# A change to a kernel

A Trainium2 kernel in Tile. Each change is traced through the code before it is run; then its result is given, and at the end why.

## The inputs

The reference program's inputs, by name, type and shape:

~~~text
L0_attn_hidden_states: float32 [1, 2048, 1024]
L0_attn_wq: float32 [1024, 1024]
L0_attn_bq: float32 [1024]
L0_attn_wk: float32 [1024, 1024]
L0_attn_bk: float32 [1024]
L0_attn_wv: float32 [1024, 1024]
L0_attn_bv: float32 [1024]
L0_attn_wl: float32 [1024, 1024]
L0_attn_bl: float32 [1024]
L0_ffn_w1: float32 [2752, 1024]
L0_ffn_w2: float32 [2752, 1024]
L0_ffn_w3: float32 [1024, 2752]
~~~

## The kernel

This version passes the check below.

~~~python
import math
from contextlib import ExitStack
import numpy as np
import concourse.bass as bass
import concourse.tile as tile
from concourse import mybir
from concourse.bass import ts
from concourse.masks import make_identity
from concourse._compat import with_exitstack
FP = mybir.dt.float32
AF = mybir.ActivationFunctionType
ALU = mybir.AluOpType
AX = mybir.AxisListType
PSUM = bass.MemoryType.PSUM
P = 128
S = 2048
E = 1024
NH = 32
D = 32
F = 2752
EPS = 1e-5
BLOCK = 64
KC = E // P
NT = S // P
NFULL = F // P
HALF = F - NFULL * P
TB = 512
NTB = S // TB
GROUPS = [list(range(g, min(g + 4, NFULL + 1))) for g in range(0, NFULL + 1, 4)]
BIG = float(2.0**100)
NF4_CODE = np.array(
    [-1.0, -0.6961928009986877, -0.5250730514526367, -0.39491748809814453,
     -0.28444138169288635, -0.18477343022823334, -0.09105003625154495, 0.0,
     0.07958029955625534, 0.16093020141124725, 0.24611230194568634,
     0.33791524171829224, 0.44070982933044434, 0.5626170039176941,
     0.7229568362236023, 1.0],
    dtype=np.float32,
)
NF4_BOUNDS = (NF4_CODE[:-1] + NF4_CODE[1:]) * np.float32(0.5)
NNEG = 7
@with_exitstack
def preln_block_kernel(
    ctx: ExitStack,
    tc: tile.TileContext,
    x: bass.AP,
    wqT: bass.AP,
    wkT: bass.AP,
    wvT: bass.AP,
    qb: bass.AP,
    kb: bass.AP,
    vb: bass.AP,
    w1: bass.AP,
    w2: bass.AP,
    w3: bass.AP,
    out: bass.AP,
):
    nc = tc.nc
    xf = x.flatten_outer_dims()
    of = out.flatten_outer_dims()
    const = ctx.enter_context(tc.tile_pool(name="const", bufs=1))
    ident = const.tile([P, P], FP, name="ident")
    make_identity(nc, ident)
    eps = const.tile([P, 1], FP, name="eps")
    nc.gpsimd.memset(eps, EPS)
    mhalf = const.tile([P, 1], FP, name="mhalf")
    nc.gpsimd.memset(mhalf, -0.5)
    edge = const.tile([P, 15], FP, name="edge")
    for i, b in enumerate(NF4_BOUNDS):
        e = np.nextafter(b, np.float32(1)) if i < NNEG else b
        nc.gpsimd.memset(edge[:, i : i + 1], -float(e) * BIG)
    x1d = [tc.dram_tile([P, E], FP, name=f"x1d{i}") for i in range(NT)]
    xTd = [tc.dram_tile([P, KC, TB], FP, name=f"xTd{t}") for t in range(NTB)]
    wd = {}
    dqp = ctx.enter_context(tc.tile_pool(name="dq", bufs=2))
    fs = ctx.enter_context(tc.tile_pool(name="fs", bufs=2))
    pools = {}
    def mean_var(pool, src, dst):
        st = pool.tile([P, 2, 6], FP, tag="st", name="st")
        for j in range(2):
            nc.vector.bn_stats(st[:, j, :], src[:, ts(j, 512)])
        nc.vector.bn_aggr(dst, st.rearrange("p a b -> p (a b)"))
    def inv_std(dst, var):
        nc.gpsimd.tensor_tensor(dst, var, eps, ALU.add)
        nc.gpsimd.tensor_tensor(dst, dst, mhalf, ALU.pow)
    jobs = []
    for g in GROUPS:
        for c in g:
            jobs += [("1", c), ("2", c)] if c < NFULL else [("12", c)]
        jobs += [("3", c) for c in g]
    def load_w(kind, c):
        h0, hn = c * P, min(P, F - c * P)
        t = dqp.tile([P, E], FP, tag="wn", name="wn")
        if kind == "3":
            nc.sync.dma_start(
                t[:, : KC * hn].rearrange("p (k h) -> p k h", h=hn),
                w3[:, h0 : h0 + hn].rearrange("(k p) h -> p k h", p=P),
            )
        elif kind == "12":
            nc.sync.dma_start(t[:hn, :], w1[h0 : h0 + hn, :])
            nc.sync.dma_start(t[hn : 2 * hn, :], w2[h0 : h0 + hn, :])
        else:
            nc.sync.dma_start(t, (w1 if kind == "1" else w2)[h0 : h0 + hn, :])
        return t
    def dequant(kind, c, wn):
        hn = min(P, F - c * P)
        n = KC * hn if kind == "3" else E
        nb = n // BLOCK
        v = wn[:, :n]
        v3 = v.rearrange("p (b e) -> p b e", e=BLOCK)
        am = fs.tile([P, 16], FP, tag="am", name="am")[:, :nb]
        rc = fs.tile([P, 16], FP, tag="rc", name="rc")[:, :nb]
        nc.vector.tensor_reduce(am, v3, AX.X, ALU.max, apply_absolute_value=True)
        nc.vector.scalar_tensor_tensor(rc, am, 0.0, am, ALU.is_equal, ALU.add)
        nc.vector.reciprocal(rc, rc)
        nc.vector.tensor_tensor(v3, v3, rc.unsqueeze(2).to_broadcast([P, nb, BLOCK]), ALU.mult)
        yield
        r = dqp.tile([P, E], FP, tag="r", name="r")[:, :n]
        for i in range(15):
            t = dqp.tile([P, E], FP, tag="sg", name="sg", bufs=3)[:, :n]
            nc.scalar.activation(t, v, AF.Identity, bias=edge[:, i : i + 1], scale=BIG)
            code = float(NF4_CODE[i + 1])
            if i == 0:
                nc.vector.tensor_scalar(r, t, code, -1.0, ALU.min, ALU.max)
            else:
                nc.vector.scalar_tensor_tensor(r, t, code, r, ALU.min, ALU.max)
            yield
        r3 = r.rearrange("p (b e) -> p b e", e=BLOCK)
        nc.vector.tensor_tensor(r3, r3, am.unsqueeze(2).to_broadcast([P, nb, BLOCK]), ALU.mult)
        yield
        q = hn if kind == "3" else P
        d = tc.dram_tile([q, KC, P], FP, name=f"wd{kind}_{c}")
        o = dqp.tile([P, KC, P], FP, tag="wo", name="wo")
        for half in range(2):
            pt = pools["psum"](half)
            for k in range(4):
                j = 4 * half + k
                nc.tensor.transpose(pt[:q, k, :], r[:, j * q : (j + 1) * q], ident)
            nc.scalar.copy(o[:q, ts(half, 4), :], pt[:q])
            yield
        nc.scalar.dma_start(d, o[:q])
        wd[kind, c] = d
    def background():
        ahead = load_w(*jobs[0])
        for n, (kind, c) in enumerate(jobs):
            wn = ahead
            if n + 1 < len(jobs):
                ahead = load_w(*jobs[n + 1])
            yield from dequant(kind, c, wn)
    bg = background()
    def advance(n):
        for _ in range(n):
            next(bg, None)
    def until(kind, c):
        while (kind, c) not in wd:
            next(bg)
    with ExitStack() as s1:
        wpool = s1.enter_context(tc.tile_pool(name="wqkv", bufs=1))
        work = s1.enter_context(tc.tile_pool(name="work", bufs=1))
        small = s1.enter_context(tc.tile_pool(name="small", bufs=2))
        ps_pj = s1.enter_context(tc.tile_pool(name="ps_pj", bufs=2, space=PSUM))
        ps_at = s1.enter_context(tc.tile_pool(name="ps_at", bufs=1, space=PSUM))
        def psum_w(half):
            if half == 0:
                pools["pt"] = ps_pj.tile([P, KC, P], FP, tag="pj", name="ptw")
            return pools["pt"][:, ts(half, 4), :]
        pools["psum"] = psum_w
        xt = {}
        def load_x(i):
            xt[i] = work.tile([P, E], FP, tag="x", name="xt", bufs=4)
            nc.sync.dma_start(xt[i], xf[ts(i, P), :])
        for i in range(2):
            load_x(i)
        biases = []
        for nm, b in (("qb", qb), ("kb", kb), ("vb", vb)):
            t = wpool.tile([P, 32], FP, tag=nm, name=nm)
            for g in range(4):
                nc.scalar.dma_start(t[g * 32 : (g + 1) * 32, :], b)
            biases.append(t)
        qb_sb, kb_sb, vb_sb = biases
        ws = []
        for nm, w in (("wq", wqT), ("wk", wkT), ("wv", wvT)):
            t = wpool.tile([P, KC, E], FP, tag=nm, name=nm)
            for k in range(KC):
                nc.sync.dma_start(t[:, k, :], w[ts(k, P), :])
            ws.append(t)
        wq_sb, wk_sb, wv_sb = ws
        def normed(src):
            mv = small.tile([P, 2], FP, tag="mv", name="mv")
            rs = small.tile([P, 1], FP, tag="rs", name="rs")
            mean_var(small, src, mv)
            inv_std(rs, mv[:, 1:2])
            xn = work.tile([P, E], FP, tag="xn", name="xn")
            nc.vector.tensor_scalar(xn, src, mv[:, 0:1], rs, ALU.subtract, ALU.mult)
            return xn
        def transposed(xn, tag, split=False):
            t = work.tile([P, KC, P], FP, tag=tag, name=tag, bufs=2)
            pt = ps_pj.tile([P, KC, P], FP, tag="pj", name="pt")
            for k in range(KC):
                nc.tensor.transpose(pt[:, k, :], xn[:, ts(k, P)], ident)
            nc.scalar.copy(t, pt)
            if not split:
                return t
            tV = work.tile([P, KC, P], FP, tag="xnV", name="xnV")
            nc.scalar.copy(
                tV.rearrange("p k (c m) -> p k c m", c=4),
                pt.rearrange("p k (m c) -> p k c m", c=4),
            )
            return t, tV
        def project(pj, lhsT, w, n):
            for k in range(KC):
                nc.tensor.matmul(
                    pj[:, ts(n, 512)],
                    lhsT[:, k, :],
                    w[:, k, ts(n, 512)],
                    start=(k == 0),
                    stop=(k == KC - 1),
                )
        def new_pj(nm):
            return ps_pj.tile([P, E], FP, tag="pj", name=nm)
        def qk_half(t, pj, n):
            nc.vector.transpose(
                t.rearrange("p s h -> p h s")[:, ts(n, 16), :],
                pj[:, ts(n, 512)].rearrange("p (h d) -> p h d", d=D),
            )
        def add_bias(t, b):
            nc.vector.tensor_tensor(t, t, b.unsqueeze(1).to_broadcast([P, 32, 32]), ALU.add)
        def scores(at, qd, kd, part):
            for s in range(16 * part, 16 * part + 16):
                c, s4 = s % 4, s // 4
                for g in range(4):
                    r = slice(g * 32, (g + 1) * 32)
                    nc.tensor.matmul(
                        at[c * 32 : (c + 1) * 32, g, s4 * 32 : (s4 + 1) * 32],
                        qd[r, s, :],
                        kd[r, s, :],
                        start=True,
                        stop=True,
                    )
        def softmax_T(at):
            sc = at[:, :, 0:256].rearrange("p g (s t) -> p g s t", t=NH)
            mx = small.tile([P, 4, 8], FP, tag="mx", name="mx")
            nc.vector.tensor_reduce(mx, sc, AX.X, ALU.max)
            pr = work.tile([P, 32, NH], FP, tag="pr", name="pr")
            nc.vector.tensor_tensor(
                pr.rearrange("p (g s) t -> p g s t", g=4),
                sc,
                mx.unsqueeze(3).to_broadcast([P, 4, 8, NH]),
                ALU.subtract,
            )
            nc.scalar.activation(pr, pr, AF.Exp, scale=1.0 / math.sqrt(D))
            sm = small.tile([P, 32], FP, tag="sm", name="sm")
            nc.vector.tensor_reduce(sm, pr, AX.X, ALU.add)
            nc.vector.reciprocal(sm, sm)
            nc.vector.tensor_tensor(pr, pr, sm.unsqueeze(2).to_broadcast([P, 32, NH]), ALU.mult)
            prT = work.tile([P, 32, NH], FP, tag="prT", name="prT")
            nc.vector.transpose(prT, pr)
            return prT
        def context(at, prT, vd, part):
            for s4 in range(4 * part, 4 * part + 4):
                for g in range(4):
                    m = 8 * g + s4
                    for c in range(4):
                        r = slice(c * 32, (c + 1) * 32)
                        nc.tensor.matmul(
                            at[g * 32 : (g + 1) * 32, c, s4 * 32 : (s4 + 1) * 32],
                            prT[r, m, :],
                            vd[r, m, :],
                            start=True,
                            stop=True,
                        )
        def residual(i, at):
            cx = work.tile([P, E], FP, tag="cx", name="cx")
            nc.vector.transpose(
                cx.rearrange("p (h d) -> p d h", d=D),
                at[:, :, 0:256].rearrange("p c (s d) -> p d s c", d=D),
            )
            x1 = work.tile([P, E], FP, tag="x1", name="x1", bufs=2)
            nc.vector.tensor_tensor(x1, xt.pop(i), cx, ALU.add)
            nc.sync.dma_start(x1d[i], x1)
            return x1
        def keep_T(i, xn):
            t = transposed(xn, "xT")
            nc.scalar.dma_start(xTd[i // 4][:, :, ts(i % 4, P)], t)
        xnT, xnV = transposed(normed(xt[0]), "xnT", split=True)
        prev = None
        for i in range(NT + 1):
            if i + 2 < NT:
                load_x(i + 2)
            go = i < NT
            if go:
                pq = new_pj("pq")
                project(pq, xnT, wq_sb, 0)
            if prev is not None:
                at = ps_at.tile([P, 4, 512], FP, tag="at", name="sc")
                scores(at, prev[0], prev[1], 0)
            if go:
                project(pq, xnT, wq_sb, 1)
            if prev is not None:
                scores(at, prev[0], prev[1], 1)
            if go:
                qd = work.tile([P, 32, NH], FP, tag="qd", name="qd")
                qk_half(qd, pq, 0)
                qk_half(qd, pq, 1)
                advance(5)
            if prev is not None:
                prT = softmax_T(at)
            if go:
                add_bias(qd, qb_sb)
                pk = new_pj("pk")
                project(pk, xnT, wk_sb, 0)
                advance(2)
                project(pk, xnT, wk_sb, 1)
                kd = work.tile([P, 32, NH], FP, tag="kd", name="kd")
                qk_half(kd, pk, 0)
                qk_half(kd, pk, 1)
                add_bias(kd, kb_sb)
                advance(4)
            if i + 1 < NT:
                xn = normed(xt[i + 1])
            if prev is not None:
                at = ps_at.tile([P, 4, 512], FP, tag="at", name="cx")
                context(at, prT, prev[2], 0)
            if go:
                pv = new_pj("pv")
                project(pv, xnV, wv_sb, 0)
            if prev is not None:
                context(at, prT, prev[2], 1)
                x1 = residual(i - 1, at)
            if go:
                advance(2)
                project(pv, xnV, wv_sb, 1)
                vd = work.tile([P, 32, D], FP, tag="vd", name="vd")
                nc.vector.transpose(
                    vd.rearrange("p m d -> p d m"), pv.rearrange("p (t d) -> p d t", d=D)
                )
                add_bias(vd, vb_sb)
            if i + 1 < NT:
                xnT, xnV = transposed(xn, "xnT", split=True)
            if prev is not None:
                keep_T(i - 1, normed(x1))
            advance(6)
            prev = (qd, kd, vd) if go else None
    big = ctx.enter_context(tc.tile_pool(name="big", bufs=1, reuse_waits="tile"))
    wT = ctx.enter_context(tc.tile_pool(name="wT", bufs=1, reuse_waits="tile"))
    hp = ctx.enter_context(tc.tile_pool(name="hp", bufs=2, reuse_waits="tile"))
    ps_gu = ctx.enter_context(tc.tile_pool(name="ps_gu", bufs=4, space=PSUM, reuse_waits="tile"))
    ps_tr = ctx.enter_context(tc.tile_pool(name="ps_tr", bufs=1, space=PSUM, reuse_waits="tile"))
    ps_po = ctx.enter_context(tc.tile_pool(name="ps_po", bufs=3, space=PSUM, reuse_waits="tile"))
    pools["psum"] = lambda half: ps_tr.tile([P, 4, P], FP, tag="tr", name="ptw")
    xT = []
    for tb in range(NTB):
        t = big.tile([P, KC, TB], FP, tag=f"xT{tb}", name=f"xT{tb}")
        nc.sync.dma_start(t, xTd[tb])
        xT.append(t)
    def load_wT(kind, c):
        until(kind, c)
        d = wd[kind, c]
        if kind == "3":
            t = wT.tile([P, E], FP, tag="w3T", name="w3T", bufs=6)
            src = d.rearrange("p k d -> p (k d)")
            if c == NFULL:
                for half in range(2):
                    nc.sync.dma_start(t[ts(half, HALF), :], src)
            else:
                nc.sync.dma_start(t, src)
        else:
            t = wT.tile([P, KC, P], FP, tag="w12T", name="w12T", bufs=4)
            nc.sync.dma_start(t, d)
        return t
    RATE = 0.72
    owed = 0.0
    def spent(us):
        nonlocal owed
        owed += us * RATE
        n = int(owed)
        owed -= n
        advance(n)
    def gate_up(pp, w, tb):
        for k in range(KC):
            nc.tensor.matmul(pp, w[:, k, :], xT[tb][:, k, :], start=(k == 0), stop=(k == KC - 1))
    def hidden(c, tbp):
        hs = []
        if c < NFULL:
            w1T, w2T = load_wT("1", c), load_wT("2", c)
            for tb in (2 * tbp, 2 * tbp + 1):
                pg = ps_gu.tile([P, TB], FP, tag="gu", name="pg")
                pu = ps_gu.tile([P, TB], FP, tag="gu", name="pu")
                gate_up(pg, w1T, tb)
                gate_up(pu, w2T, tb)
                si = hp.tile([P, TB], FP, tag="si", name="si")
                nc.scalar.activation(si, pg, AF.Silu)
                h = hp.tile([P, TB], FP, tag="h", name="h", bufs=10)
                nc.vector.tensor_tensor(h, si, pu, ALU.mult)
                hs.append(h)
                spent(13.7)
        else:
            w = load_wT("12", c)
            si = hp.tile([P, TB], FP, tag="si", name="si")
            h = hp.tile([P, TB], FP, tag="h", name="h", bufs=10)
            for j in range(2):
                pp = ps_gu.tile([P, TB], FP, tag="gu", name="pgu")
                gate_up(pp, w, 2 * tbp + j)
                r = ts(j, HALF)
                nc.scalar.activation(si[r, :], pp[:HALF, :], AF.Silu)
                nc.vector.tensor_tensor(h[r, :], si[r, :], pp[HALF:, :], ALU.mult)
            hs = [h, h]
        return hs
    def down(g, tbp, hs):
        w3T = {c: load_wT("3", c) for c in g}
        full = [c for c in g if c < NFULL]
        last = g is GROUPS[-1]
        for q in range(4):
            at = []
            for j in range(2):
                i = 8 * tbp + 4 * j + q
                a = hp.tile([P, E], FP, tag="acc", name="acc", bufs=4)
                nc.sync.dma_start(a, x1d[i])
                at.append((i, a))
            for n in range(2):
                pos = []
                for j in range(2):
                    po = ps_po.tile([P, 512], FP, tag="po", name="po")
                    for c in full:
                        nc.tensor.matmul(
                            po,
                            hs[c][j][:, ts(q, P)],
                            w3T[c][:, ts(n, 512)],
                            start=(c == g[0]),
                            stop=(c == g[-1]),
                        )
                    pos.append(po)
                if g[-1] == NFULL:
                    for j in range(2):
                        r = ts(j, HALF)
                        nc.tensor.matmul(
                            pos[j],
                            hs[NFULL][j][r, ts(q, P)],
                            w3T[NFULL][r, ts(n, 512)],
                            start=False,
                            stop=True,
                        )
                for j in range(2):
                    a = at[j][1][:, ts(n, 512)]
                    nc.vector.tensor_tensor(a, a, pos[j], ALU.add)
                spent(1.7 * len(full))
            for i, a in at:
                nc.sync.dma_start(of[ts(i, P), :] if last else x1d[i], a)
    late = None
    for g in GROUPS:
        for tbp in range(2):
            hs = {}
            for c in g:
                hs[c] = hidden(c, tbp)
                if late is not None:
                    down(*late)
                    late = None
            late = (g, tbp, hs)
    down(*late)
_OUTS = [((1, S, E), "float32")]
def kernel(**inputs):
    import numpy as _np
    import concourse.bacc as _bacc
    import concourse.tile as _tile
    from concourse import mybir as _mybir
    from concourse.bass_utils import run_bass_kernel_spmd as _run
    a = {k: _np.asarray(v) for k, v in inputs.items()}
    given = {
        "x": a["L0_attn_hidden_states"],
        "wqT": a["L0_attn_wq"].T,
        "wkT": a["L0_attn_wk"].T,
        "wvT": a["L0_attn_wv"].T,
        "qb": a["L0_attn_bq"].reshape(NH, D).T,
        "kb": a["L0_attn_bk"].reshape(NH, D).T,
        "vb": a["L0_attn_bv"].reshape(NH, D),
        "w1": a["L0_ffn_w1"],
        "w2": a["L0_ffn_w2"],
        "w3": a["L0_ffn_w3"],
    }
    nc = _bacc.Bacc("TRN2", target_bir_lowering=False, num_devices=1)
    arrays, args = {}, []
    for name, v in given.items():
        v = _np.ascontiguousarray(v)
        arrays[f"in_{name}_dram"] = v
        args.append(nc.dram_tensor(f"in_{name}_dram", v.shape, _mybir.dt.from_np(v.dtype), kind="ExternalInput").ap())
    for i, (shape, dtype) in enumerate(_OUTS):
        dt = _mybir.dt.from_np(_np.dtype(dtype))
        args.append(nc.dram_tensor(f"out_{i}_dram", shape, dt, kind="ExternalOutput").ap())
    with _tile.TileContext(nc) as tc:
        preln_block_kernel(tc, *args)
    r = _run(nc, [arrays], core_ids=[0])
    got = tuple(r.results[0][f"out_{i}_dram"] for i in range(len(_OUTS)))
    return got[0]
~~~

## The check

Each version is built for the chip and then run in the instruction-level simulator with its race detector on. The run must end, and the outputs must be finite and agree with the reference within bounds. A version can fail by a data race, a semaphore race, a deadlock, NaN or inf, wrong values, a read of memory that it has not written, or a refusal by the build. The simulator fills memory that was never written with NaN and refuses most reads of bytes that still belong to an earlier tile. Tile gives a tile its slot at its first write; tiles of one tag take their slots in the order in which the code first writes them, while other ready work may be reordered; a deadlock over slots is found when the kernel is built.

## Change 1, to the kernel above

~~~diff
--- before.py
+++ after.py
@@ -25,7 +25,9 @@
 NFULL = F // P
 HALF = F - NFULL * P
 TB = 512
-NTB = S // TB
+NTBP = S // (2 * TB)
+RATE = 0.78
+XOPS = ("B11", "B12", "B21", "B22", "T1", "T2", "T3", "T4")
 GROUPS = [list(range(g, min(g + 4, NFULL + 1))) for g in range(0, NFULL + 1, 4)]
 BIG = float(2.0**100)
 NF4_CODE = np.array(
@@ -69,11 +71,15 @@
         e = np.nextafter(b, np.float32(1)) if i < NNEG else b
         nc.gpsimd.memset(edge[:, i : i + 1], -float(e) * BIG)
     x1d = [tc.dram_tile([P, E], FP, name=f"x1d{i}") for i in range(NT)]
-    xTd = [tc.dram_tile([P, KC, TB], FP, name=f"xTd{t}") for t in range(NTB)]
+    xd = {
+        (op, t): tc.dram_tile([P, 4, TB], FP, name=f"xd{op}_{t}")
+        for op in XOPS
+        for t in range(NTBP)
+    }
     wd = {}
     dqp = ctx.enter_context(tc.tile_pool(name="dq", bufs=2))
     fs = ctx.enter_context(tc.tile_pool(name="fs", bufs=2))
-    pools = {}
+    hook = {}
     def mean_var(pool, src, dst):
         st = pool.tile([P, 2, 6], FP, tag="st", name="st")
         for j in range(2):
@@ -89,7 +95,7 @@
         jobs += [("3", c) for c in g]
     def load_w(kind, c):
         h0, hn = c * P, min(P, F - c * P)
-        t = dqp.tile([P, E], FP, tag="wn", name="wn")
+        t = dqp.tile([P, E], FP, tag="wn", name="wn", bufs=3)
         if kind == "3":
             nc.sync.dma_start(
                 t[:, : KC * hn].rearrange("p (k h) -> p k h", h=hn),
@@ -101,72 +107,98 @@
         else:
             nc.sync.dma_start(t, (w1 if kind == "1" else w2)[h0 : h0 + hn, :])
         return t
-    def dequant(kind, c, wn):
+    wops = {}
+    def finish(kind, c, v):
         hn = min(P, F - c * P)
-        n = KC * hn if kind == "3" else E
-        nb = n // BLOCK
-        v = wn[:, :n]
-        v3 = v.rearrange("p (b e) -> p b e", e=BLOCK)
-        am = fs.tile([P, 16], FP, tag="am", name="am")[:, :nb]
-        rc = fs.tile([P, 16], FP, tag="rc", name="rc")[:, :nb]
-        nc.vector.tensor_reduce(am, v3, AX.X, ALU.max, apply_absolute_value=True)
-        nc.vector.scalar_tensor_tensor(rc, am, 0.0, am, ALU.is_equal, ALU.add)
-        nc.vector.reciprocal(rc, rc)
-        nc.vector.tensor_tensor(v3, v3, rc.unsqueeze(2).to_broadcast([P, nb, BLOCK]), ALU.mult)
-        yield
-        r = dqp.tile([P, E], FP, tag="r", name="r")[:, :n]
-        for i in range(15):
-            t = dqp.tile([P, E], FP, tag="sg", name="sg", bufs=3)[:, :n]
-            nc.scalar.activation(t, v, AF.Identity, bias=edge[:, i : i + 1], scale=BIG)
-            code = float(NF4_CODE[i + 1])
-            if i == 0:
-                nc.vector.tensor_scalar(r, t, code, -1.0, ALU.min, ALU.max)
-            else:
-                nc.vector.scalar_tensor_tensor(r, t, code, r, ALU.min, ALU.max)
-            yield
-        r3 = r.rearrange("p (b e) -> p b e", e=BLOCK)
-        nc.vector.tensor_tensor(r3, r3, am.unsqueeze(2).to_broadcast([P, nb, BLOCK]), ALU.mult)
-        yield
         q = hn if kind == "3" else P
-        d = tc.dram_tile([q, KC, P], FP, name=f"wd{kind}_{c}")
-        o = dqp.tile([P, KC, P], FP, tag="wo", name="wo")
+        if kind != "2":
+            wops["t"] = dqp.tile([P, 8, 4, P], FP, tag="wop", name="wop", bufs=1)
+        o = wops["t"]
+        first = 2 if kind == "2" else 0
         for half in range(2):
-            pt = pools["psum"](half)
+            pt = hook["psum"](half)
             for k in range(4):
                 j = 4 * half + k
-                nc.tensor.transpose(pt[:q, k, :], r[:, j * q : (j + 1) * q], ident)
-            nc.scalar.copy(o[:q, ts(half, 4), :], pt[:q])
-            yield
-        nc.scalar.dma_start(d, o[:q])
+                nc.tensor.transpose(pt[:q, k, :], v[:, j * q : (j + 1) * q], ident)
+            nc.scalar.copy(o[:q, first + half], pt[:q])
+        if kind == "1":
+            return
+        if kind == "2":
+            a11, a12, a21, a22, s1, s2, s3, s4 = (o[:, n] for n in range(8))
+            nc.vector.tensor_tensor(s1, a21, a22, ALU.add)
+            nc.vector.tensor_tensor(s2, s1, a11, ALU.subtract)
+            nc.vector.tensor_tensor(s3, a11, a21, ALU.subtract)
+            nc.vector.tensor_tensor(s4, a12, s2, ALU.subtract)
+        n = 8 if kind == "2" else 2
+        d = tc.dram_tile([q, n, 4, P], FP, name=f"wd{kind}_{c}")
+        nc.sync.dma_start(d, o[:q, :n])
         wd[kind, c] = d
+    pending = []
+    def flush():
+        while pending:
+            finish(*pending.pop())
     def background():
         ahead = load_w(*jobs[0])
         for n, (kind, c) in enumerate(jobs):
             wn = ahead
             if n + 1 < len(jobs):
                 ahead = load_w(*jobs[n + 1])
-            yield from dequant(kind, c, wn)
+            w = KC * min(P, F - c * P) if kind == "3" else E
+            nb = w // BLOCK
+            v = wn[:, :w]
+            v3 = v.rearrange("p (b e) -> p b e", e=BLOCK)
+            am = fs.tile([P, 16], FP, tag="am", name="am")[:, :nb]
+            rc = fs.tile([P, 16], FP, tag="rc", name="rc")[:, :nb]
+            nc.vector.tensor_reduce(am, v3, AX.X, ALU.max, apply_absolute_value=True)
+            nc.vector.scalar_tensor_tensor(rc, am, 0.0, am, ALU.is_equal, ALU.add)
+            nc.vector.reciprocal(rc, rc)
+            nc.vector.tensor_tensor(v3, v3, rc.unsqueeze(2).to_broadcast([P, nb, BLOCK]), ALU.mult)
+            yield
+            r = dqp.tile([P, E], FP, tag="r", name="r", bufs=1)[:, :w]
+            for i in range(15):
+                t = dqp.tile([P, E], FP, tag="sg", name="sg")[:, :w]
+                nc.scalar.activation(t, v, AF.Identity, bias=edge[:, i : i + 1], scale=BIG)
+                code = float(NF4_CODE[i + 1])
+                if i == 0:
+                    nc.vector.tensor_scalar(r, t, code, -1.0, ALU.min, ALU.max)
+                else:
+                    nc.vector.scalar_tensor_tensor(r, t, code, r, ALU.min, ALU.max)
+                if i >= 5 and hook["free"]:
+                    flush()
+                yield
+            nc.vector.tensor_tensor(
+                v3,
+                r.rearrange("p (b e) -> p b e", e=BLOCK),
+                am.unsqueeze(2).to_broadcast([P, nb, BLOCK]),
+                ALU.mult,
+            )
+            pending.append((kind, c, v))
+            yield
     bg = background()
     def advance(n):
         for _ in range(n):
             next(bg, None)
     def until(kind, c):
         while (kind, c) not in wd:
-            next(bg)
+            if next(bg, flush) is flush:
+                flush()
     with ExitStack() as s1:
         wpool = s1.enter_context(tc.tile_pool(name="wqkv", bufs=1))
         work = s1.enter_context(tc.tile_pool(name="work", bufs=1))
         small = s1.enter_context(tc.tile_pool(name="small", bufs=2))
-        ps_pj = s1.enter_context(tc.tile_pool(name="ps_pj", bufs=2, space=PSUM))
+        ps_pj = s1.enter_context(tc.tile_pool(name="ps_pj", bufs=1, space=PSUM))
         ps_at = s1.enter_context(tc.tile_pool(name="ps_at", bufs=1, space=PSUM))
+        s1.enter_context(tc.manual_schedule(engines={nc.tensor.engine}))
+        def two_banks(which, nm):
+            return ps_pj.tile([P, E], FP, tag=f"pj{which}", name=nm)
         def psum_w(half):
             if half == 0:
-                pools["pt"] = ps_pj.tile([P, KC, P], FP, tag="pj", name="ptw")
-            return pools["pt"][:, ts(half, 4), :]
-        pools["psum"] = psum_w
+                hook["pt"] = two_banks("B", "ptw")
+            return hook["pt"][:, ts(half, 512)].rearrange("p (k h) -> p k h", h=P)
+        hook.update(psum=psum_w, free=False)
         xt = {}
         def load_x(i):
-            xt[i] = work.tile([P, E], FP, tag="x", name="xt", bufs=4)
+            xt[i] = work.tile([P, E], FP, tag="x", name="xt", bufs=2)
             nc.sync.dma_start(xt[i], xf[ts(i, P), :])
         for i in range(2):
             load_x(i)
@@ -180,32 +212,36 @@
         ws = []
         for nm, w in (("wq", wqT), ("wk", wkT), ("wv", wvT)):
             t = wpool.tile([P, KC, E], FP, tag=nm, name=nm)
-            for k in range(KC):
-                nc.sync.dma_start(t[:, k, :], w[ts(k, P), :])
+            for n in range(2 if nm == "wq" else 1):
+                m = 512 if nm == "wq" else E
+                for k in range(KC):
+                    nc.sync.dma_start(t[:, k, ts(n, m)], w[ts(k, P), ts(n, m)])
             ws.append(t)
         wq_sb, wk_sb, wv_sb = ws
-        def normed(src):
+        def normed(src, dst):
             mv = small.tile([P, 2], FP, tag="mv", name="mv")
             rs = small.tile([P, 1], FP, tag="rs", name="rs")
             mean_var(small, src, mv)
             inv_std(rs, mv[:, 1:2])
-            xn = work.tile([P, E], FP, tag="xn", name="xn")
-            nc.vector.tensor_scalar(xn, src, mv[:, 0:1], rs, ALU.subtract, ALU.mult)
-            return xn
-        def transposed(xn, tag, split=False):
-            t = work.tile([P, KC, P], FP, tag=tag, name=tag, bufs=2)
-            pt = ps_pj.tile([P, KC, P], FP, tag="pj", name="pt")
+            nc.vector.tensor_scalar(dst, src, mv[:, 0:1], rs, ALU.subtract, ALU.mult)
+            return dst
+        def normed_x(i):
+            return normed(xt.pop(i), work.tile([P, E], FP, tag="xn", name="xn"))
+        def transposed(xn, which):
+            pt = two_banks(which, "pt").rearrange("p (k t) -> p k t", t=P)
             for k in range(KC):
                 nc.tensor.transpose(pt[:, k, :], xn[:, ts(k, P)], ident)
-            nc.scalar.copy(t, pt)
-            if not split:
-                return t
-            tV = work.tile([P, KC, P], FP, tag="xnV", name="xnV")
+            return pt
+        def inputs_T(xn):
+            pt = transposed(xn, "B")
+            xnT = work.tile([P, KC, P], FP, tag="xnT", name="xnT")
+            nc.scalar.copy(xnT, pt)
+            xnV = work.tile([P, KC, P], FP, tag="xnV", name="xnV")
             nc.scalar.copy(
-                tV.rearrange("p k (c m) -> p k c m", c=4),
+                xnV.rearrange("p k (c m) -> p k c m", c=4),
                 pt.rearrange("p k (m c) -> p k c m", c=4),
             )
-            return t, tV
+            return xnT, xnV
         def project(pj, lhsT, w, n):
             for k in range(KC):
                 nc.tensor.matmul(
@@ -215,8 +251,6 @@
                     start=(k == 0),
                     stop=(k == KC - 1),
                 )
-        def new_pj(nm):
-            return ps_pj.tile([P, E], FP, tag="pj", name=nm)
         def qk_half(t, pj, n):
             nc.vector.transpose(
                 t.rearrange("p s h -> p h s")[:, ts(n, 16), :],
@@ -269,105 +303,139 @@
                             stop=True,
                         )
         def residual(i, at):
-            cx = work.tile([P, E], FP, tag="cx", name="cx")
+            cx = work.tile([P, 32, NH], FP, tag="pr", name="cx").rearrange("p a b -> p (a b)")
             nc.vector.transpose(
                 cx.rearrange("p (h d) -> p d h", d=D),
                 at[:, :, 0:256].rearrange("p c (s d) -> p d s c", d=D),
             )
-            x1 = work.tile([P, E], FP, tag="x1", name="x1", bufs=2)
-            nc.vector.tensor_tensor(x1, xt.pop(i), cx, ALU.add)
+            xr = work.tile([P, E], FP, tag="xr", name="xr")
+            nc.sync.dma_start(xr, xf[ts(i, P), :])
+            x1 = work.tile([P, E], FP, tag="x1", name="x1")
+            nc.vector.tensor_tensor(x1, xr, cx, ALU.add)
             nc.sync.dma_start(x1d[i], x1)
-            return x1
-        def keep_T(i, xn):
-            t = transposed(xn, "xT")
-            nc.scalar.dma_start(xTd[i // 4][:, :, ts(i % 4, P)], t)
-        xnT, xnV = transposed(normed(xt[0]), "xnT", split=True)
-        prev = None
+            return normed(x1, x1)
+        even = {}
+        def keep_T(i, x1n, which):
+            t = work.tile([P, 2, 4, P], FP, tag=f"xT{i % 2}", name="xT")
+            nc.scalar.copy(t.rearrange("p a k t -> p (a k) t"), transposed(x1n, which))
+            cols = ts(i // 2 % 4, P)
+            tbp = i // 8
+            names = ("B11", "B21") if i % 2 == 0 else ("B12", "B22")
+            for n in range(2):
+                nc.sync.dma_start(xd[names[n], tbp][:, :, cols], t[:, n])
+            if i % 2 == 0:
+                even["t"] = t
+                return
+            b11, b21 = even["t"][:, 0], even["t"][:, 1]
+            b12, b22 = t[:, 0], t[:, 1]
+            u = work.tile([P, 4, 4, P], FP, tag="xU", name="xU")
+            nc.vector.tensor_tensor(u[:, 0], b12, b11, ALU.subtract)
+            nc.vector.tensor_tensor(u[:, 1], b22, u[:, 0], ALU.subtract)
+            nc.vector.tensor_tensor(u[:, 2], b22, b12, ALU.subtract)
+            nc.vector.tensor_tensor(u[:, 3], b21, u[:, 1], ALU.subtract)
+            for n in range(4):
+                nc.sync.dma_start(xd[f"T{n + 1}", tbp][:, :, cols], u[:, n])
+        xnT, xnV = inputs_T(normed_x(0))
+        prev = x1n = None
         for i in range(NT + 1):
             if i + 2 < NT:
                 load_x(i + 2)
             go = i < NT
-            if go:
-                pq = new_pj("pq")
-                project(pq, xnT, wq_sb, 0)
             if prev is not None:
                 at = ps_at.tile([P, 4, 512], FP, tag="at", name="sc")
+            if go:
+                pq = two_banks("A", "pq")
+                project(pq, xnT, wq_sb, 0)
+                qd = work.tile([P, 32, NH], FP, tag="qd", name="qd", bufs=2)
+                qk_half(qd, pq, 0)
+            flush()
+            if go:
+                project(pq, xnT, wq_sb, 1)
+                qk_half(qd, pq, 1)
+            if prev is not None:
                 scores(at, prev[0], prev[1], 0)
             if go:
-                project(pq, xnT, wq_sb, 1)
+                advance(3)
+                add_bias(qd, qb_sb)
+                pk = two_banks("B", "pk")
+                project(pk, xnT, wk_sb, 0)
+            if x1n is not None:
+                keep_T(i - 2, x1n, "A" if go else "B")
             if prev is not None:
                 scores(at, prev[0], prev[1], 1)
-            if go:
-                qd = work.tile([P, 32, NH], FP, tag="qd", name="qd")
-                qk_half(qd, pq, 0)
-                qk_half(qd, pq, 1)
-                advance(5)
-            if prev is not None:
                 prT = softmax_T(at)
             if go:
-                add_bias(qd, qb_sb)
-                pk = new_pj("pk")
-                project(pk, xnT, wk_sb, 0)
                 advance(2)
                 project(pk, xnT, wk_sb, 1)
                 kd = work.tile([P, 32, NH], FP, tag="kd", name="kd")
                 qk_half(kd, pk, 0)
                 qk_half(kd, pk, 1)
                 add_bias(kd, kb_sb)
+            if i + 1 < NT:
+                xn = normed_x(i + 1)
+            if go:
                 advance(4)
-            if i + 1 < NT:
-                xn = normed(xt[i + 1])
-            if prev is not None:
-                at = ps_at.tile([P, 4, 512], FP, tag="at", name="cx")
-                context(at, prT, prev[2], 0)
-            if go:
-                pv = new_pj("pv")
+                pv = two_banks("A", "pv")
                 project(pv, xnV, wv_sb, 0)
             if prev is not None:
-                context(at, prT, prev[2], 1)
-                x1 = residual(i - 1, at)
+                cx = ps_at.tile([P, 4, 512], FP, tag="at", name="cx")
+                context(cx, prT, prev[2], 0)
+            if i + 1 < NT:
+                nextT = inputs_T(xn)
             if go:
-                advance(2)
+                advance(4)
                 project(pv, xnV, wv_sb, 1)
+            if prev is not None:
+                context(cx, prT, prev[2], 1)
+                x1n = residual(i - 1, cx)
+            if go:
                 vd = work.tile([P, 32, D], FP, tag="vd", name="vd")
                 nc.vector.transpose(
                     vd.rearrange("p m d -> p d m"), pv.rearrange("p (t d) -> p d t", d=D)
                 )
                 add_bias(vd, vb_sb)
+                advance(3)
+            prev = (qd, kd, vd) if go else None
             if i + 1 < NT:
-                xnT, xnV = transposed(xn, "xnT", split=True)
-            if prev is not None:
-                keep_T(i - 1, normed(x1))
-            advance(6)
-            prev = (qd, kd, vd) if go else None
-    big = ctx.enter_context(tc.tile_pool(name="big", bufs=1, reuse_waits="tile"))
-    wT = ctx.enter_context(tc.tile_pool(name="wT", bufs=1, reuse_waits="tile"))
-    hp = ctx.enter_context(tc.tile_pool(name="hp", bufs=2, reuse_waits="tile"))
-    ps_gu = ctx.enter_context(tc.tile_pool(name="ps_gu", bufs=4, space=PSUM, reuse_waits="tile"))
+                xnT, xnV = nextT
+        keep_T(NT - 1, x1n, "B")
+    opp = ctx.enter_context(tc.tile_pool(name="op", bufs=1, reuse_waits="tile"))
+    wT = ctx.enter_context(tc.tile_pool(name="wT", bufs=2, reuse_waits="tile"))
+    hp = ctx.enter_context(tc.tile_pool(name="hp", bufs=1, reuse_waits="tile"))
+    ps_z = ctx.enter_context(tc.tile_pool(name="ps_z", bufs=2, space=PSUM, reuse_waits="tile"))
+    ps_q = ctx.enter_context(tc.tile_pool(name="ps_q", bufs=2, space=PSUM, reuse_waits="tile"))
+    ps_r = ctx.enter_context(tc.tile_pool(name="ps_r", bufs=1, space=PSUM, reuse_waits="tile"))
     ps_tr = ctx.enter_context(tc.tile_pool(name="ps_tr", bufs=1, space=PSUM, reuse_waits="tile"))
-    ps_po = ctx.enter_context(tc.tile_pool(name="ps_po", bufs=3, space=PSUM, reuse_waits="tile"))
-    pools["psum"] = lambda half: ps_tr.tile([P, 4, P], FP, tag="tr", name="ptw")
-    xT = []
-    for tb in range(NTB):
-        t = big.tile([P, KC, TB], FP, tag=f"xT{tb}", name=f"xT{tb}")
-        nc.sync.dma_start(t, xTd[tb])
-        xT.append(t)
-    def load_wT(kind, c):
-        until(kind, c)
-        d = wd[kind, c]
-        if kind == "3":
-            t = wT.tile([P, E], FP, tag="w3T", name="w3T", bufs=6)
-            src = d.rearrange("p k d -> p (k d)")
-            if c == NFULL:
-                for half in range(2):
-                    nc.sync.dma_start(t[ts(half, HALF), :], src)
-            else:
-                nc.sync.dma_start(t, src)
+    ps_po = ctx.enter_context(tc.tile_pool(name="ps_po", bufs=2, space=PSUM, reuse_waits="tile"))
+    hook.update(psum=lambda half: ps_tr.tile([P, 4, P], FP, tag="tr", name="ptw"), free=True)
+    ctx.enter_context(tc.manual_schedule(engines={nc.tensor.engine}))
+    ops = {}
+    def load_op(name, tbp):
+        tag = "T1" if name == "B12" else name
+        t = opp.tile([P, 4, TB], FP, tag=tag, name=f"x{name}")
+        nc.sync.dma_start(t, xd[name, tbp])
+        ops[tag] = (name, tbp, t)
+    def op(name, tbp):
+        tag = "T1" if name == "B12" else name
+        if ops.get(tag, (None, None))[:2] != (name, tbp):
+            load_op(name, tbp)
+        return ops[tag][2]
+    def load_w12(c, plain=False):
+        until("2", c)
+        t = wT.tile([P, 7, 4, P], FP, tag="w12", name="w12")
+        if plain:
+            nc.sync.dma_start(t[:, 0:4], wd["2", c][:, 0:4])
         else:
-            t = wT.tile([P, KC, P], FP, tag="w12T", name="w12T", bufs=4)
-            nc.sync.dma_start(t, d)
+            nc.sync.dma_start(t[:, 0:2], wd["2", c][:, 0:2])
+            nc.sync.dma_start(t[:, 2:7], wd["2", c][:, 3:8])
         return t
-    RATE = 0.72
+    def load_w3(c):
+        until("3", c)
+        t = wT.tile([P, E], FP, tag="w3", name="w3", bufs=5)
+        src = wd["3", c].rearrange("p a k d -> p (a k d)")
+        for r in (ts(0, HALF), ts(1, HALF)) if c == NFULL else (slice(0, P),):
+            nc.sync.dma_start(t[r, :], src)
+        return t
     owed = 0.0
     def spent(us):
         nonlocal owed
@@ -375,50 +443,103 @@
         n = int(owed)
         owed -= n
         advance(n)
-    def gate_up(pp, w, tb):
-        for k in range(KC):
-            nc.tensor.matmul(pp, w[:, k, :], xT[tb][:, k, :], start=(k == 0), stop=(k == KC - 1))
-    def hidden(c, tbp):
+    def new_h():
+        return hp.tile([P, TB], FP, tag="h", name="h", bufs=10)
+    def mm4(dst, w, xop, start, stop):
+        for k in range(4):
+            nc.tensor.matmul(
+                dst,
+                w[:, k, :],
+                xop[:, k, :],
+                start=start and k == 0,
+                stop=stop and k == 3,
+                skip_group_check=True,
+            )
+    def plain_block(c, tbp):
+        w = load_w12(c, plain=True)
         hs = []
-        if c < NFULL:
-            w1T, w2T = load_wT("1", c), load_wT("2", c)
-            for tb in (2 * tbp, 2 * tbp + 1):
-                pg = ps_gu.tile([P, TB], FP, tag="gu", name="pg")
-                pu = ps_gu.tile([P, TB], FP, tag="gu", name="pu")
-                gate_up(pg, w1T, tb)
-                gate_up(pu, w2T, tb)
-                si = hp.tile([P, TB], FP, tag="si", name="si")
-                nc.scalar.activation(si, pg, AF.Silu)
-                h = hp.tile([P, TB], FP, tag="h", name="h", bufs=10)
-                nc.vector.tensor_tensor(h, si, pu, ALU.mult)
-                hs.append(h)
-                spent(13.7)
-        else:
-            w = load_wT("12", c)
+        for j in range(2):
+            zs = []
+            for m in range(2):
+                z = ps_z.tile([P, TB], FP, tag="z", name="z")
+                mm4(z, w[:, 2 * m], op(f"B1{j + 1}", tbp), True, False)
+                mm4(z, w[:, 2 * m + 1], op(f"B2{j + 1}", tbp), False, True)
+                zs.append(z)
             si = hp.tile([P, TB], FP, tag="si", name="si")
-            h = hp.tile([P, TB], FP, tag="h", name="h", bufs=10)
-            for j in range(2):
-                pp = ps_gu.tile([P, TB], FP, tag="gu", name="pgu")
-                gate_up(pp, w, 2 * tbp + j)
-                r = ts(j, HALF)
-                nc.scalar.activation(si[r, :], pp[:HALF, :], AF.Silu)
-                nc.vector.tensor_tensor(h[r, :], si[r, :], pp[HALF:, :], ALU.mult)
-            hs = [h, h]
+            nc.scalar.activation(si, zs[0], AF.Silu)
+            h = new_h()
+            nc.vector.tensor_tensor(h, si, zs[1], ALU.mult)
+            hs.append(h)
+            spent(13.7)
         return hs
+    class Unit:
+        A = {1: 0, 2: 1, 3: 6, 4: 2, 5: 3, 6: 4, 7: 5}
+        B = {1: "B11", 2: "B21", 3: "B22", 4: "T4", 5: "T1", 6: "T2", 7: "T3"}
+        def __init__(self, c, tbp):
+            self.c, self.tbp = c, tbp
+            self.w = load_w12(c)
+        def mul(self, n, dst, start, stop):
+            mm4(dst, self.w[:, self.A[n]], op(self.B[n], self.tbp), start, stop)
+            spent(3.43)
+        def first(self):
+            self.z = ps_z.tile([P, TB], FP, tag="z", name="z")
+            self.mul(1, self.z, True, False)
+            self.g0 = hp.tile([P, TB], FP, tag="g0", name="g0", bufs=2)
+            nc.scalar.copy(self.g0, self.z)
+        def middle(self):
+            q = self.q = ps_q.tile([P, TB], FP, tag="q", name="q")
+            self.mul(7, q, True, False)
+            self.mul(6, self.z, False, False)
+            u2 = self.u2 = hp.tile([P, TB], FP, tag="u2", name="u2", bufs=2)
+            nc.scalar.copy(u2, self.z)
+            r = ps_r.tile([P, TB], FP, tag="r", name="rr")
+            self.mul(2, r, True, True)
+            nc.vector.tensor_tensor(self.g0, self.g0, r, ALU.add)
+            nc.scalar.activation(self.g0, self.g0, AF.Silu)
+            self.mul(5, self.z, False, False)
+            u4 = hp.tile([P, TB], FP, tag="u4", name="u4")
+            nc.scalar.copy(u4, self.z)
+            self.h = [new_h(), new_h()]
+            nc.vector.tensor_tensor(self.h[1], u4, q, ALU.add)
+        def last(self):
+            self.mul(3, self.z, False, True)
+            si = hp.tile([P, TB], FP, tag="si", name="si")
+            nc.scalar.activation(si, self.z, AF.Silu)
+            nc.vector.tensor_tensor(self.h[1], self.h[1], si, ALU.mult)
+            self.mul(4, self.q, False, True)
+            nc.vector.tensor_tensor(self.h[0], self.u2, self.q, ALU.add)
+            nc.vector.tensor_tensor(self.h[0], self.h[0], self.g0, ALU.mult)
+            return self.h
+    class Half:
+        def __init__(self, tbp):
+            until("12", NFULL)
+            self.tbp = tbp
+            self.w = wT.tile([P, 7, 4, P], FP, tag="w12", name="w12h")
+            nc.sync.dma_start(self.w[:, 0:2], wd["12", NFULL])
+            self.si = hp.tile([P, TB], FP, tag="si", name="si")
+            self.h = new_h()
+        def part(self, j):
+            z = ps_z.tile([P, TB], FP, tag="z", name="z")
+            mm4(z, self.w[:, 0], op(f"B1{j + 1}", self.tbp), True, False)
+            mm4(z, self.w[:, 1], op(f"B2{j + 1}", self.tbp), False, True)
+            r = ts(j, HALF)
+            nc.scalar.activation(self.si[r, :], z[:HALF, :], AF.Silu)
+            nc.vector.tensor_tensor(self.h[r, :], self.si[r, :], z[HALF:, :], ALU.mult)
+            spent(6.87)
     def down(g, tbp, hs):
-        w3T = {c: load_wT("3", c) for c in g}
+        w3T = {c: load_w3(c) for c in g}
         full = [c for c in g if c < NFULL]
         last = g is GROUPS[-1]
         for q in range(4):
             at = []
-            for j in range(2):
-                i = 8 * tbp + 4 * j + q
-                a = hp.tile([P, E], FP, tag="acc", name="acc", bufs=4)
+            for j in (1, 0):
+                i = 8 * tbp + 2 * q + j
+                a = hp.tile([P, E], FP, tag="acc", name="acc", bufs=3)
                 nc.sync.dma_start(a, x1d[i])
-                at.append((i, a))
+                at.append((i, j, a))
             for n in range(2):
                 pos = []
-                for j in range(2):
+                for i, j, a in at:
                     po = ps_po.tile([P, 512], FP, tag="po", name="po")
                     for c in full:
                         nc.tensor.matmul(
@@ -427,35 +548,52 @@
                             w3T[c][:, ts(n, 512)],
                             start=(c == g[0]),
                             stop=(c == g[-1]),
+                            skip_group_check=True,
                         )
                     pos.append(po)
                 if g[-1] == NFULL:
-                    for j in range(2):
+                    for (i, j, a), po in zip(at, pos):
                         r = ts(j, HALF)
                         nc.tensor.matmul(
-                            pos[j],
-                            hs[NFULL][j][r, ts(q, P)],
+                            po,
+                            hs[NFULL][r, ts(q, P)],
                             w3T[NFULL][r, ts(n, 512)],
                             start=False,
                             stop=True,
+                            skip_group_check=True,
                         )
-                for j in range(2):
-                    a = at[j][1][:, ts(n, 512)]
-                    nc.vector.tensor_tensor(a, a, pos[j], ALU.add)
+                for (i, j, a), po in zip(at, pos):
+                    nc.vector.tensor_tensor(a[:, ts(n, 512)], a[:, ts(n, 512)], po, ALU.add)
                 spent(1.7 * len(full))
-            for i, a in at:
+            for i, j, a in at:
                 nc.sync.dma_start(of[ts(i, P), :] if last else x1d[i], a)
-    late = None
-    for g in GROUPS:
-        for tbp in range(2):
-            hs = {}
-            for c in g:
-                hs[c] = hidden(c, tbp)
-                if late is not None:
-                    down(*late)
-                    late = None
-            late = (g, tbp, hs)
-    down(*late)
+    passes = []
+    for n, g in enumerate(GROUPS):
+        for tbp in (0, 1) if n % 2 == 0 else (1, 0):
+            passes.append((g, tbp))
+    units = [(c, tbp) for g, tbp in passes for c in g if 0 < c < NFULL or tbp == 1 and c == 0]
+    hs = {0: plain_block(0, 0)}
+    now = Unit(*units.pop(0))
+    now.first()
+    for g, tbp in passes:
+        half = None
+        while now is not None and now.tbp == tbp and now.c in g:
+            unit = now
+            unit.middle()
+            now = Unit(*units.pop(0)) if units else None
+            if g[-1] == NFULL and now is not None and now.tbp != tbp or now is None:
+                half = Half(tbp)
+                half.part(0)
+            else:
+                now.first()
+            hs[unit.c] = unit.last()
+        if half is not None:
+            half.part(1)
+            hs[NFULL] = half.h
+            if now is not None:
+                now.first()
+        down(g, tbp, hs)
+        hs = {}
 _OUTS = [((1, S, E), "float32")]
 def kernel(**inputs):
     import numpy as _np
~~~

### Trace

1. Hunks in order.
- Constants: `NTBP` = 2, `RATE` = 0.78, eight operand names in `XOPS`.
- DRAM: `xTd` becomes `xd[op, t]`, each [128, 4, 512].
- Background: `wn` goes to 3 slots, `sg` to 2, `r` to 1, and the new tag `wop` is 16 KiB in 1 slot. `finish`/`flush`/`pending` replace the tail of `dequant`.
- Stage 1: `pj` splits into tags `pjA` and `pjB`, one slot each. PE falls under `tc.manual_schedule(engines={nc.tensor.engine})`. `x` goes to 2 slots, `qd` to 2, and `xr`, `xT0`, `xT1`, `xU` are new. `cx` shares tag `pr`.
- Stage 2: pools `op`, `wT`, `hp`, `ps_z`, `ps_q`, `ps_r`, `ps_tr`, `ps_po`; PE again under manual scheduling; `plain_block`, `Unit`, `Half` and a reordered `down`.

2. Does stage 1 fit SBUF? `dq` is 12288 + 4096 + 8192 + 16384 = 40960. `wqkv` is 98304 + 384 = 98688. `work` is x 8192, xn/xnT/xnV 12288, qd 8192, kd/vd/pr/prT 16384, xr/x1 8192, xT0/xT1 8192, xU 8192 = 69632. The sum is 209280, and the same three pools before the change give 36864 + 98688 + 73728 = 209280. `const`, `fs` and `small` are unchanged and add under 2 KiB. The limit is about 208 KiB by the Trainium skill's SBUF page, so it fits.
PSUM: pjA 2 + pjB 2 + at 4 = 8 banks. Stage 2: 2 + 2 + 1 + 1 + 2 = 8.
Stage 2 SBUF: 40960 + 57344 + 49152 + 45056, about 188 KiB.

3. Can `pending.pop()` take "2" before "1"? A job yields 17 times, and an iteration of stage 1 advances 3+2+4+4+3 = 16. One `flush()` per iteration therefore finds at most one entry. In stage 2 `if i >= 5 and hook["free"]` flushes in the next job. "1" then "2" of one `c` are consecutive jobs, so `wops["t"]` is the right tile. `wn` n+3 is loaded at the start of job n+2, by which time `finish` n has been emitted: three slots suffice.

4. Is the algebra right? Store order is a11, a12, a21, a22, s1..s4. `load_w12` drops index 2, giving a11, a12, a22, s1, s2, s3, s4 at 0..6. `A` maps products 1..7 to a11, a12, s4, a22, s1, s2, s3. T1 = b12−b11, T2 = b22−T1, T3 = b22−b12, T4 = b21−T2.
z runs P1, P1+P6 = U2, U2+P5 = U4, U4+P3 = C12. g0 = P1+P2 = C11. `h[1]` = U4+P7 = C22. `h[0]` = U2+P7+P4 = C21, with the sign carried by T4. All four are the Winograd results.
Token order: `cols = ts(i // 2 % 4, P)`, and `down` uses `8 * tbp + 2 * q + j`; these agree.

5. Is copying z inside an accumulation group sound? The Trainium skill's PSUM page allows a synchronised read of a partial sum, and ScalarE access does not alter the written bits. `z` owns its bank, so no other `start` clears it. `start=start and k == 0` is false for P6, P5 and P3, which therefore add.

6. Stage 1 slots under fixed PE order. A passes pq → keep_T → pv → next pq, and B passes ptw → pk → inputs_T. Each predecessor's evacuation precedes the next writer in code. `xnV` has one slot, and the new copy precedes `project(pv, xnV, wv_sb, 1)` in code. The transposes feeding it do not wait for that copy, so PE reaches the projection, the old `xnV` is released, and the copy follows. `xT0` for i=2 comes after the odd tile's reads of `even["t"]`. `keep_T` runs at i=2 for tile 0, at i=16 for tile 14, and after the loop for tile 15. No cycle appears here.

7. Stage 2, ordinary trips. Pass (G0,0) has units 1, 2, 3. The order is u1.middle, `Unit` u2, u2.first, u1.last, u2.middle, `Unit` u3. Tag `w12` has two slots, from `wT` with `bufs=2`. u3's weights need u1's slot, whose last readers `mul(3)` and `mul(4)` precede in PE order. z (2), q (2), g0 (2) and u2 (2) rotate likewise. `h` holds 8 of its 10 slots across `down`. A middle pass such as (G2,1) behaves the same.

8. Pass (G5,1). GROUPS[5] = [20, 21], and n = 5 gives tbp order (1, 0), so the remaining units are (20,1), (20,0). On entry `now` is Unit(20,1), call it U, with `first` done. The loop runs `unit.middle()` and then `now = Unit(*units.pop(0))`. This calls `load_w12(20)` and DMA-writes a second `w12` tile, V.w.
The test `g[-1] == NFULL and now is not None and now.tbp != tbp` is true (0 != 1). So `Half(1)` runs `wT.tile([P, 7, 4, P], FP, tag="w12", name="w12h")` and DMA-writes `self.w[:, 0:2]`.
Which slot does it get? The live `w12` tiles are U.w and V.w, both first written earlier. V.w is read only by V's products, all after this point. U.w is still to be read in `unit.last()`: `self.mul(3, ...)` reads index 6 and `self.mul(4, ...)` index 2. Neither slot is free.

9. Can U.w be released first? In code `half.part(0)` comes before `hs[unit.c] = unit.last()`. `part(0)` issues `mm4(z, self.w[:, 0], ...)`, which needs the DMA into `w12h`. That DMA needs U.w's slot, released only after `mul(3)` and `mul(4)`. Under `manual_schedule` on the tensor engine those matmuls stand behind `part(0)`.
The cycle: part(0) matmul → w12h load → release of U.w → mul(4) → PE order → part(0) matmul. Without the manual schedule PE could take P3 and P4 first. The printed lines do not show the body of `manual_schedule`, but its name and engine argument say that code order is kept on PE.

10. Does the last pass share this? At (G5,0) `units` is empty and `now` is None. Only V.w and `w12h` are live, so two slots are enough. The fault belongs to pass (G5,1) alone.

11. Remaining suspicion: `si` now has one slot, and `Half.si` stays live across `unit.last`'s own `si`. PE does P3 and P4 without that `si`, then `part(1)` takes the z slot freed by `part(0)`. `Half.si` is then released and the silu follows on ScalarE, which may reorder. No second cycle forms. `part(1)`'s B12 takes the T1 slot after `mul(5)`, which is already past.

12. Weighing. Algebra, space, PSUM banks and initialisation close. One fault stands: three live `w12` tiles in two slots, with the release behind the waiter in fixed PE order. It does not depend on timing, since first writes follow code order. The build is expected to find the slot deadlock before any value is computed. The remaining doubt is how strictly the manual schedule binds PE.

Verdict before the run: it deadlocks (chance of passing: 8 in 100).

### Result

The version deadlocked.

~~~text
DeadlockException: Deadlock detected!
Tile xB11_14440 (needed by I-14441, InstDMACopy from kernel.py::416) is waiting for a slot of tag 'B11' of pool 'op' (bufs=1); all of that tag's slots are held by xB11_13879.
Tile xB21_14572 (needed by I-14573, InstDMACopy from kernel.py::416) is waiting for a slot of tag 'B21' of pool 'op' (bufs=1); all of that tag's slots are held by xB21_14044.
Tile xB22_14606 (needed by I-14607, InstDMACopy from kernel.py::416) is waiting for a slot of tag 'B22' of pool 'op' (bufs=1); all of that tag's slots are held by xB22_14073.
Tile xT4_14615 (needed by I-14616, InstDMACopy from kernel.py::416) is waiting for a slot of tag 'T4' of pool 'op' (bufs=1); all of that tag's slots are held by xT4_14082.
Tile w12h_14398 (needed by I-14399, InstDMACopy from kernel.py::518) is waiting for a slot of tag 'w12' of pool 'wT' (bufs=2); all of that tag's slots are held by w12_14217, w12_14395.
Tile acc_14492 (needed by I-14493, InstDMACopy from kernel.py::538) is waiting for a slot of tag 'acc' (without tag= or offset=, a tile's tag is its name) of pool 'hp' (bufs=3); all of that tag's slots are held by acc_14468, acc_14470, acc_14490.
Tile xT1_14580 (needed by I-14581, InstDMACopy from kernel.py::416) is waiting for a slot of tag 'T1' of pool 'op' (bufs=1); all of that tag's slots are held by xB12_14427.
If the tiles on a line above must be live at the same time, raise bufs= for their tag or give some of them another tag.
  line 626, in kernel: with _tile.TileContext(nc) as tc:
~~~

## Trying a fix

Steps 8 and 9 found it: w12h_14398 is the tile of `Half(1)`, and w12_14217 and w12_14395 are U.w and V.w. The other lines of the message follow from the halted PE. `Half` needs its own slot; two of the seven operand blocks suffice.

~~~diff
--- before.py
+++ after.py
@@ -515,5 +515,5 @@
             until("12", NFULL)
             self.tbp = tbp
-            self.w = wT.tile([P, 7, 4, P], FP, tag="w12", name="w12h")
+            self.w = wT.tile([P, 2, 4, P], FP, tag="w12h", name="w12h", bufs=1)
             nc.sync.dma_start(self.w[:, 0:2], wd["12", NFULL])
             self.si = hp.tile([P, TB], FP, tag="si", name="si")
~~~

`part(0)` no longer waits for U.w, so P3 and P4 can follow. `Half(0)` waits only for `part(1)` of `Half(1)`, earlier in PE order. Stage 2 grows by 4096 to 196608 bytes per partition, plus under 2 KiB, below about 208 KiB. The new risk is what the deadlock hid: the single `si` slot, held until `part(1)` while `unit.last` waits, plus values never yet computed. ScalarE may reorder, so `si` should close. Chance of passing: 85 in 100.

The patched version passed the check.

The run confirms that a slot of its own for `Half` ends the deadlock and that the single `si` slot closes; the patched version was not run on a chip. The patch cures the fault for the check and gives up no overlap, only 4096 bytes per partition. A third `w12` slot would likely also do, at 14336 bytes; no run tried it.

## Why change 1 failed

The deciding rule, from code and message: a tag needs as many slots as it has live tiles wherever the last readers of all the older ones stand behind the newest tile's first reader in an engine's fixed order.

Before the change, `w12T` had four slots, each chunk's matmuls stood in code before the next chunk's loads, and no `manual_schedule` bound PE.

On a chip. The build stops while the instructions are being ordered, so no program exists and nothing reaches a chip.

The trace in hindsight. Steps 8 and 9 decided it. The recounts hold: 209280 bytes before and after in stage 1, 192512 (188 KiB) in stage 2 before the patch, 17 yields against 16 advances, and the seven Winograd products.

Step 9 rested on the unprinted body of `manual_schedule`, and said so. The refusal fits in-order PE without proving its exact rule.

Step 11's suspicion about the single `si` slot is settled: the patched version keeps `part(0)`, `last`, `part(1)` in that order with the same slot. Step 11's `B12` on T1 also stays there. The deadlock itself tests none of the values that steps 3 to 5 argue for; the patched version leaves the lines of steps 3 to 6 unchanged and passes.

To carry over. When software pipelining prefetches the next unit's weights and a special case takes another tile of the same tag, count the tiles still to be read at that line against `bufs`. Then check whether, in the engine's fixed order, the last readers of enough of the older tiles come before the first reader of the newest.
